# A change to a kernel

A Trainium2 kernel in raw Bass. Each change is traced through the code before it is run; then its result is given, and at the end why.

## The inputs

The reference program's inputs, by name, type and shape:

~~~text
x: float32 [8, 256, 256]
ctx_1024: float32 [8, 256, 256]
g_xattn: float32 [1]
g_ffn: float32 [1]
L0_xattn_Wq: float32 [256, 256]
L0_xattn_Wk: float32 [256, 256]
L0_xattn_Wv: float32 [256, 256]
L0_ffn_clip_x: float32 [1]
L0_ffn_clip_down: float32 [1]
L0_ffn_w_gate: float32 [704, 256]
L0_ffn_w_up: float32 [704, 256]
L0_ffn_w_down: float32 [256, 704]
~~~

## The kernel

This version passes the check below. Parts that the changes do not touch are left out, as marked.

~~~python
from contextlib import ExitStack
import concourse.bass as bass
from concourse import mybir
P = 128
F32 = mybir.dt.float32
BF16 = mybir.dt.bfloat16
I16 = mybir.dt.int16
ALU = mybir.AluOpType
ACT = mybir.ActivationFunctionType
AX = mybir.AxisListType
QMAX = 127.0
LN_EPS = 1e-5
MASKED = -1e30
def at_least(engine, sem, value):
    if not isinstance(value, int) or value > 0:
        engine.wait_ge(sem, value)
def wait_alone(engine, sem, value, met):
    if not isinstance(value, int):
        engine.wait_ge(*met)
    engine.wait_ge(sem, value)
def gated_block(nc, x, ctx_in, g_xattn, g_ffn, Wq, Wk, Wv, clip_x, clip_down, w_gate, w_up, w_down, out):
    B, S, D = x.shape
    I = w_gate.shape[0]
    KT = D // P
    QT = S // P
    NT = B * QT
    HALF = B * S // 2
    CH = 512
    FULL = I // P
    REST = I - FULL * P
    SLOTS = FULL + 1
    assert S == 256 and D == 256 and REST == P // 2 and B % 2 == 0 and HALF == 2 * CH
    STEPS = NT // 2
# ... lines 34 to 37 left out
    with ExitStack() as stack:
        def sb(name, shape, dt=F32):
            return stack.enter_context(nc.sbuf_tensor(name, shape, dt))
        def sem(name):
            return stack.enter_context(nc.semaphore(name))
# ... lines 43 to 46 left out
        wv_sb = sb("wv_sb", [P, KT, D])
        wgu = sb("wgu", [P, SLOTS, 2, D])
        wd = sb("wd", [P, KT, SLOTS * P])
        scalars = sb("scalars", [P, 4])
        tanh_g = sb("tanh_g", [P, 2])
        exp_clip = sb("exp_clip", [P, 2])
# ... lines 53 to 58 left out
        ones = sb("ones", [P, P])
        minus_half = sb("minus_half", [P, QT])
        a_sb = sb("a_sb", [P, KT, D])
        wvT = sb("wvT", [P, KT, D])
# ... lines 63 to 83 left out
        wmax = sb("wmax", [P, SLOTS, 2])
        wscale = sb("wscale", [P, SLOTS, 2])
        winv = sb("winv", [P, SLOTS, 2])
        wgu_i16 = sb("wgu_i16", [P, 2, 2, D], I16)
        wgu_q = sb("wgu_q", [P, SLOTS, 2, D], BF16)
# ... lines 89 to 91 left out
        wd_i16 = sb("wd_i16", [P, KT, SLOTS * P], I16)
        wd_q = sb("wd_q", [P, KT, SLOTS * P], BF16)
        wguT = sb("wguT", [P, SLOTS, 2, KT, P], BF16)
        wdT = sb("wdT", [P, SLOTS, D], BF16)
        wd_diag = sb("wd_diag", [P, KT, P])
        wd_row = sb("wd_row", [P, D])
        col_max = sb("col_max", [P, 2])
        global_max = sb("global_max", [P, 2])
        act_scale = sb("act_scale", [P, 2])
        act_inv = sb("act_inv", [P, 2])
# ... lines 102 to 117 stand in the diff
            return ps[:, n, :].rearrange("p (t d) -> p t d", t=2)
        def x1_pair(c):
            return xs[:].rearrange("p (s c) d -> p s c d", s=2)[:, :, bass.ds(c, 1), :].rearrange(
                "p s c d -> p s (c d)")
        def ffn_pair(c):
# ... lines 123 to 134 stand in the diff
        clip_step = sem("clip_step")
        wv_tr = sem("wv_tr")
        a_mm = sem("a_mm")
        wvT_ready = sem("wvT_ready")
        a_ready = sem("a_ready")
# ... lines 140 to 157 left out
        x1_done = sem("x1_done")
        bn2_done = sem("bn2_done")
# ... lines 160 to 163 left out
        tr2_done = sem("tr2_done")
        xn2T_ready = sem("xn2T_ready")
        xmax_done = sem("xmax_done")
        wmax_done = sem("wmax_done")
        wscale_done = sem("wscale_done")
# ... lines 169 to 182 left out
        wd_row_ready = sem("wd_row_ready")
# ... lines 184 to 191 left out
        gate_done = [sem(f"gate_done{h}") for h in range(2)]
        up_done = [sem(f"up_done{h}") for h in range(2)]
        silu_warm = sem("silu_warm")
        silu_done = [sem(f"silu_done{h}") for h in range(2)]
        unit_scale_done = sem("unit_scale_done")
        up_out_done = sem("up_out_done")
        hid_done = [sem(f"hid_done{h}") for h in range(2)]
        hmax_done = sem("hmax_done")
        out_scale_done = sem("out_scale_done")
        hq_int_act = sem("hq_int_act")
        hq_int_dve = sem("hq_int_dve")
        hq_ready = sem("hq_ready")
        down_done = sem("down_done")
# ... lines 205 to 210 left out
        def _(sp):
            def load_x(b, j, p):
                at_least(sp, x_in[p], 16 * j)
                sp.dma_start(xs[:, bass.ds(QT * b, QT), :], x_tiles[:, bass.ds(QT * b, QT), :]).then_inc(x_in[p], 16)
            def load_ctx(b, j, p):
                at_least(sp, ctx_tr_done, b - 1)
                sp.dma_start(ctx_nat[p][:], ctx_tiles[:, bass.ds(QT * b, QT), :]).then_inc(c_in[p], 16)
            load_x(0, 0, 0)
# ... lines 219 to 224 stand in the diff
            for n, w in enumerate((w_gate, w_up)):
                sp.dma_start(wgu[:, 0:FULL, n, :],
                             w[0:FULL * P, :].rearrange("(t p) d -> p t d", p=P)).then_inc(wgu_in, 16)
                for q in range(2):
                    sp.dma_start(wgu[q * REST:(q + 1) * REST, FULL, n, :], w[FULL * P:I, :]).then_inc(wgu_in, 16)
            with sp.Fori(1, B // 2) as j:
# ... lines 231 to 233 left out
            def store(c):
                sp.dma_start(out_tiles[:, :, bass.ds(c, 1), :].rearrange("p s c d -> p s (c d)"),
                             x1_pair(c)).then_inc(stored, 16)
            with sp.Fori(0, STEPS - 1) as c:
                sp.wait_ge(res_done, c + 1)
                store(c)
            sp.wait_ge(last_res_done, 1)
            store(STEPS - 1)
# ... lines 242 to 257 stand in the diff
                nc.gpsimd.tensor_tensor(dst[p][:], var[p][:], minus_half[:], ALU.pow).then_inc(done, 1)
            rstd(0, 0, var1_done, var1, rstd1, rstd1_done)
            rstd(1, 1, var1_done, var1, rstd1, rstd1_done)
            with pool.Fori(0, B // 2 - 1) as j:
                for p in range(2):
                    b = 2 * j + p
                    rstd(b + 2, p, var1_done, var1, rstd1, rstd1_done)
# ... lines 265 to 283 stand in the diff
                    for t in range(QT):
# ... lines 285 to 290 stand in the diff
                    for t in range(QT):
                        last = nc.tensor.transpose(bank2(XT)[:, e, t * P:(t + 1) * P],
                                                   xn[p][:, t, e * P:(e + 1) * P], ident[:])
                last.then_inc(tr_done, 1)
            def project_queries(b, p):
                pe.wait_ge(xnT_ready, b + 1)
                at_least(pe, uT_ready, b)
                for f in range(KT):
                    for e in range(KT):
                        last = nc.tensor.matmul(bank2(U)[:, f, :], a_sb[:, e, f * P:(f + 1) * P], xnT[p][:, e, :],
                                                start=(e == 0), stop=(e == KT - 1))
                last.then_inc(u_done, 1)
            def scores(b, p):
                pe.wait_ge(uT_ready, b + 1)
                pe.wait_ge(ctxT_ready, b + 1)
                at_least(pe, exp_done, b)
                for k, (c0, n) in enumerate(((0, S), (S, P))):
                    for f in range(KT):
                        nc.tensor.matmul(bank(SC)[:, c0:c0 + n], ctxT[p][:, f, k * P:(k + 1) * P],
                                         uT[p][:, f, k * P:S], start=(f == 0), stop=False)
                    last = nc.tensor.matmul(bank(SC)[:, c0:c0 + P], ident_bf[:], causal[:], start=False, stop=True)
                last.then_inc(scores_done, 1)
            def values(b, p):
                pe.wait_ge(ctxT_ready, b + 1)
                at_least(pe, vh_ready, b)
                for k in range(QT):
                    for e in range(KT):
                        last = nc.tensor.matmul(bank2(VH)[:, k, :], ctxT[p][:, e, k * P:(k + 1) * P], wvT[:, e, :],
                                                start=(e == 0), stop=(e == KT - 1))
                last.then_inc(vh_done, 1)
            def attend(b, p):
                pe.wait_ge(exp_done, b + 1)
                pe.wait_ge(vh_ready, b + 1)
                nc.tensor.matmul(bank2(OUT)[:, 0, :], probs0[p][:, 0:P], vh[p][:, 0, :], start=True, stop=True)
                nc.tensor.matmul(bank2(OUT)[:, 1, :], probs0[p][:, P:S], vh[p][:, 0, :], start=True, stop=False)
                nc.tensor.matmul(bank2(OUT)[:, 1, :], probs1[p][:], vh[p][:, 1, :], start=False,
                                 stop=True).then_inc(attn_done, 1)
            def transposes2(b, p):
                pe.wait_ge(xn2_ready, b + 1)
                for e in range(KT):
                    for t in range(QT):
# ... lines 332 to 355 stand in the diff
            with pe.Fori(0, B // 2 - 1) as j:
                for p in range(2):
# ... lines 358 to 364 stand in the diff
            def turn_gate_up(n, bk):
                view = ps[:, bk, :].bitcast(BF16).rearrange("p (s n k i) -> p s n k i", s=2, n=2, k=KT)
                for s in range(2):
                    for g in range(2):
                        for k in range(KT):
# ... lines 370 to 387 stand in the diff
                    for t in range(KT):
                        last = nc.tensor.transpose(view[:, s, t * P:(t + 1) * P], wd_q[:, t, i0:i0 + P], ident_bf[:])
                last.then_inc(wd_tr, 1)
# ... lines 391 to 396 stand in the diff
                pe.wait_ge(col_max_done, n + 1)
                nc.tensor.matmul(bank(bk)[:, 0:P], col_max[:, n:n + 1].to_broadcast([P, P]), ident[:], start=True,
                                 stop=True).then_inc(max_spread, 1)
            spread_max(0, OUT)
            pe.wait_ge(wguT_ready, 3)
            pe.wait_ge(wd_row_ready, 1)
            pe.wait_ge(global_max_done, 1)
            pe.wait_ge(wdT_ready, 2)
            pe.wait_ge(xn2T_ready, B)
            def gate_banks_read(half):
                return silu_done[half]
            def up_banks_read(half):
                return hid_done[0] if half == 0 else up_out_done
            def hidden(i, half):
                for g, (read, done) in enumerate(((gate_banks_read(half), gate_done[half]),
                                                  (up_banks_read(half), up_done[half]))):
                    at_least(pe, read, i)
                    for c in range(2):
                        if isinstance(i, int) and g == 0:
                            pe.wait_ge(xq_ready, 2 * half + c + 1)
                        for k in range(KT):
                            col = (2 * half + c) * CH
                            last = nc.tensor.matmul(
                                bank(4 * half + 2 * g + c),
                                wguT[:, bass.ds(i, 1), g, k, :].rearrange("p s i -> p (s i)"),
                                xq[:, k, col:col + CH], start=(k == 0), stop=(k == KT - 1))
                    last.then_inc(done, 1)
            for half in range(2):
                hidden(0, half)
# ... lines 426 to 441 stand in the diff
                pe.wait_ge(hq_ready, c + 1)
                at_least(pe, ffn_done, c - 1)
                for half in range(2):
                    dst = bank(2 * p + half)[:, 0:D]
                    for i in range(FULL):
                        nc.tensor.matmul(dst, hq[p][:, 2 * i + half, :], wdT[:, i, :], start=(i == 0), stop=False)
                    rows = slice(half * REST, (half + 1) * REST)
                    last = nc.tensor.matmul(dst, hq[p][rows, 2 * FULL, :], wdT[rows, FULL, :], start=False, stop=True)
                last.then_inc(down_done, 1)
            for p in range(2):
                down(p, p)
            with pe.Fori(1, STEPS // 2) as k:
                for p in range(2):
                    down(2 * k + p, p)
        @block.scalar
        def _(act):
# ... lines 458 to 466 stand in the diff
            def ctxT_out(b, p):
                act.wait_ge(ctx_tr_done, b + 1)
                nc.scalar.copy(ctxT[p][:], bank2(CT)).then_inc(ctxT_ready, 1)
            def uT_out(b, p):
                act.wait_ge(u_done, b + 1)
                nc.scalar.copy(uT[p][:], bank2(U)).then_inc(uT_ready, 1)
            def exponentials(b, p):
                act.wait_ge(max_done, b + 1)
                nc.scalar.activation(probs0[p][:], bank(SC)[:, 0:S], ACT.Exp, bias=neg_max[p][:, 0:1],
                                     accum_out=row_sum[p][:, 0:1])
                nc.scalar.activation(probs1[p][:], bank(SC)[:, S:S + P], ACT.Exp, bias=neg_max[p][:, 1:2],
                                     accum_out=row_sum[p][:, 1:2]).then_inc(exp_done, 1)
            def values_out(b, p):
                act.wait_ge(vh_done, b + 1)
                act.wait_ge(inv_sum_done, b + 1)
                for k in range(QT):
                    last = nc.scalar.activation(vh[p][:, k, :], bank2(VH)[:, k, :], ACT.Copy,
# ... lines 484 to 490 stand in the diff
                for g in range(2):
                    last = nc.scalar.activation(wgu_i16[:, p, g, :],
# ... lines 493 to 586 stand in the diff
                wait_alone(dve, x_in[p], 16 * (j + 1), (x_in[p], 16))
                for t in range(QT):
                    last = nc.vector.bn_stats(bn1[:, t, :],
                                              xs[:, bass.ds(QT * b + t, 1), :].rearrange("p t d -> p (t d)"))
# ... lines 591 to 597 left out
            def apply1(b, p):
                dve.wait_ge(rstd1_done, b + 1)
                at_least(dve, tr_done, b - 1)
                for t in range(QT):
                    last = nc.vector.tensor_scalar(xn[p][:, t, :],
                                                   xs[:, bass.ds(QT * b + t, 1), :].rearrange("p t d -> p (t d)"),
                                                   mv1[p][:, t, 0:1], rstd1[p][:, t:t + 1], ALU.subtract, ALU.mult)
                last.then_inc(xn_ready, 1)
            def row_max(b, p):
                dve.wait_ge(scores_done, b + 1)
                nc.vector.tensor_reduce(neg_max[p][:, 0:1], bank(SC)[:, 0:S], AX.X, ALU.max, negate=True)
                nc.vector.tensor_reduce(neg_max[p][:, 1:2], bank(SC)[:, S:S + P], AX.X, ALU.max,
                                        negate=True).then_inc(max_done, 1)
            def invert_sum(b, p):
                dve.wait_ge(exp_done, b + 1)
                nc.vector.reciprocal(inv_sum[p][:], row_sum[p][:]).then_inc(inv_sum_done, 1)
            def residual(b):
                dve.wait_ge(attn_done, b + 1)
                rows = xs[:, bass.ds(QT * b, QT), :]
                nc.vector.tensor_tensor(rows, bank2(OUT), rows, ALU.add).then_inc(x1_done, 1)
            def stats2(b, p):
                for t in range(QT):
                    last = nc.vector.bn_stats(bn2[:, t, :],
                                              xs[:, bass.ds(QT * b + t, 1), :].rearrange("p t d -> p (t d)"))
                last.then_inc(bn2_done, 1)
            def variance2(b, p):
                for t in range(QT):
                    last = nc.vector.bn_aggr(mv2[p][:, t, :], bn2[:, t, :])
                last.then_inc(mv2_done, 1)
                dve.wait_ge(mv2_done, b + 1)
                nc.vector.tensor_scalar(var2[p][:], mv2[p][:, :, 1], LN_EPS, None, ALU.add).then_inc(var2_done, 1)
            def apply2(b, p):
                dve.wait_ge(rstd2_done, b + 1)
                for t in range(QT):
                    last = nc.vector.tensor_scalar(xn2[p][:, t, :],
                                                   xs[:, bass.ds(QT * b + t, 1), :].rearrange("p t d -> p (t d)"),
                                                   mv2[p][:, t, 0:1], rstd2[p][:, t:t + 1], ALU.subtract, ALU.mult)
                last.then_inc(xn2_ready, 1)
            def largest2(b, p):
                dve.wait_ge(xn2_ready, b + 1)
                nc.vector.tensor_reduce(xmax[:, bass.ds(b, 1)], xn2[p][:].rearrange("p t d -> p (t d)"), AX.X,
                                        ALU.max, apply_absolute_value=True).then_inc(xmax_done, 1)
            def slot(t, s):
                return t[:, bass.ds(s, 1), :].rearrange("p s n -> p (s n)")
            def weight_max(s):
                nc.vector.tensor_reduce(slot(wmax, s), wgu[:, bass.ds(s, 1), :, :].rearrange("p s n d -> p (s n) d"),
                                        AX.X, ALU.max, apply_absolute_value=True).then_inc(wmax_done, 1)
            def weight_scale(s):
                dve.wait_ge(wmax_done, s + 1)
                nc.vector.tensor_scalar(slot(wscale, s), slot(wmax, s), 1.0 / QMAX, None,
                                        ALU.mult).then_inc(wscale_done, 1)
            def weight_inverse(s):
                nc.vector.reciprocal(slot(winv, s), slot(wscale, s)).then_inc(winv_done, 1)
            def weight_to_bf16(s, p):
                dve.wait_ge(wint_done, s + 1)
                nc.vector.tensor_scalar(wgu_q[:, bass.ds(s, 1), :, :].rearrange("p s n d -> p (s n d)"),
                                        wgu_i16[:, p, :, :].rearrange("p n d -> p (n d)"), 0.0, None,
                                        ALU.add).then_inc(wgu_q_done, 1)
# ... lines 656 to 660 left out
            dve.wait_ge(exp_clip_done, 1)
            nc.vector.tensor_scalar(one_exp[:], exp_clip[:], 1.0, None, ALU.add).then_inc(clip_step, 1)
# ... lines 663 to 665 left out
            nc.vector.tensor_scalar(clip_scale[:], sig_clip[:], 1.0 / QMAX, None, ALU.mult).then_inc(clip_step, 1)
            dve.wait_ge(wd_in, 16 * 2)
            nc.vector.tensor_reduce(wdmax[:], wd[:], AX.X, ALU.max, apply_absolute_value=True).then_inc(wdmax_done, 1)
            dve.wait_ge(wdmax_done, 1)
            nc.vector.tensor_scalar(wdscale[:], wdmax[:], 1.0 / QMAX, None, ALU.mult).then_inc(wdscale_done, 1)
# ... lines 671 to 673 left out
            for t in range(KT):
                last = nc.vector.tensor_scalar(wd_diag[:, t, :], ident[:], wdscale[:, t:t + 1], None, ALU.mult)
            last.then_inc(wd_diag_done, 1)
            invert_sum(0, 0)
            dve.wait_ge(wgu_in, 16 * 6)
            with dve.Fori(0, B // 2 - 1) as j:
                for p in range(2):
                    b = 2 * j + p
                    weight_max(b)
                    stats1(b + 2, j + 1, p)
# ... lines 684 to 719 stand in the diff
                nc.vector.tensor_reduce(col_max[:, n:n + 1], parts, AX.X, ALU.max).then_inc(col_max_done, 1)
                dve.wait_ge(max_spread, n + 1)
                nc.vector.tensor_reduce(global_max[:, n:n + 1], bank(bk)[:, 0:P], AX.X, ALU.max).then_inc(
                    global_max_done, 1)
                dve.wait_ge(global_max_done, n + 1)
                dve.wait_ge(clip_step, 3)
                nc.vector.tensor_scalar(act_scale[:, n:n + 1], global_max[:, n:n + 1], clip_scale[:, n:n + 1], None,
                                        ALU.mult).then_inc(act_scale_done, 1)
                dve.wait_ge(act_scale_done, n + 1)
                nc.vector.reciprocal(act_inv[:, n:n + 1], act_scale[:, n:n + 1]).then_inc(act_inv_done, 1)
            global_scale(0, OUT, xmax[:], xmax_done, B)
            dve.wait_ge(act_inv_done, 1)
            dve.wait_ge(xn2T_ready, B)
            for c in (0, 1, 2, 3):
                cols = (slice(None), slice(None), slice(c * CH, (c + 1) * CH))
                if c % 2 == 0:
                    nc.vector.tensor_scalar(xq_i16[cols], xn2T[cols], act_inv[:, 0:1], None, ALU.mult).then_inc(
                        xq_int_done[0], 1)
                dve.wait_ge(xq_int_done[c % 2], c // 2 + 1)
                nc.vector.tensor_scalar(xq[cols], xq_i16[cols], QMAX, -QMAX - 1, ALU.min, ALU.max).then_inc(
                    xq_ready, 1)
                if c == 0:
                    nc.vector.tensor_scalar(gu_scale[:], wscale[:], act_scale[:, 0:1], None, ALU.mult).then_inc(
                        gu_scale_done, 1)
            def product(i):
                dve.wait_ge(up_done[0], i + 1)
                dve.wait_ge(silu_done[0], i + 1)
# ... lines 747 to 753 stand in the diff
                n = 2 * i + half
                nc.vector.tensor_reduce(hmax[:, bass.ds(n, 1)],
                                        hid[:, bass.ds(n, 1), :].rearrange("p s n -> p (s n)"), AX.X, ALU.max,
                                        apply_absolute_value=True).then_inc(hmax_done, 1)
            dve.wait_ge(gu_scale_done, 1)
            product(0)
# ... lines 760 to 780 stand in the diff
                    hq_ready, 1)
            def scale_out(c, p):
                dve.wait_ge(down_done, c + 1)
                for half in range(2):
# ... lines 785 to 804 stand in the diff
    import numpy as np
    import concourse.bacc as bacc
    from concourse.bass_utils import run_bass_kernel_spmd
# ... lines 808 to 818 left out
~~~

## The check

Each version is built for the chip and then run in the instruction-level simulator with its race detector on. The run must end, and the outputs must be finite and agree with the reference within bounds. A version can fail by a data race, a semaphore race, a deadlock, NaN or inf, wrong values, a read of memory that it has not written, or a refusal by the build. The simulator fills memory that was never written with NaN and refuses most reads of bytes that still belong to an earlier tile.

## Change 1, to the kernel above

~~~diff
--- before.py
+++ after.py
@@ -102,16 +102,18 @@
         gu_scale = sb("gu_scale", [P, SLOTS, 2])
         xq_i16 = sb("xq_i16", [P, KT, B * S], I16)
         xq = sb("xq", [P, KT, B * S], BF16)
-        silu = [sb(f"silu{p}", [P, HALF]) for p in range(2)]
-        unit_scale = sb("unit_scale", [P, 2])
+        silu0 = sb("silu0", [P, HALF])
+        wgu_space = wgu[:].rearrange("p s n d -> p (s n d)")
+        silu1 = [wgu_space[:, p * HALF:(p + 1) * HALF] for p in range(2)]
+        unit_scale = [sb(f"unit_scale{p}", [P, 2]) for p in range(2)]
         hid = sb("hid", [P, 2 * FULL + 1, HALF])
-        hmax = sb("hmax", [P, 2 * FULL + 1])
+        hmax = sb("hmax", [P, 2 * FULL + 2])
         out_scale = sb("out_scale", [P, D])
-        up_sb = sb("up_sb", [P, HALF])
+        up_sb = [wgu_space[:, 2 * HALF:3 * HALF], sb("up_sb1", [P, HALF])]
         hq_i16 = [sb(f"hq_i16_{p}", [P, 2 * FULL + 1, P], I16) for p in range(2)]
         hq = [sb(f"hq{p}", [P, 2 * FULL + 1, P], BF16) for p in range(2)]
         ps = stack.enter_context(nc.psum_tensor("ps", [P, 8, CH], F32))
-        XT, CT, U, SC, VH, OUT, X2T, MISC = range(8)
+        XT, CT, U, SC, VH, OUT, X2T, WV = range(8)
         def bank(n):
             return ps[:, n, :]
         def bank2(n):
@@ -123,12 +125,14 @@
             return xn2T[:, :, bass.ds(c * D, D)]
         qk_in = sem("qk_in")
         wv_in = sem("wv_in")
-        scalars_in = sem("scalars_in")
+        gains_in = sem("gains_in")
+        clips_in = sem("clips_in")
         x_in = [sem(f"x_in{p}") for p in range(2)]
         c_in = [sem(f"c_in{p}") for p in range(2)]
         wgu_in = sem("wgu_in")
         wd_in = sem("wd_in")
         zeroed = sem("zeroed")
+        ones_set = sem("ones_set")
         consts = sem("consts")
         tanh_done = sem("tanh_done")
         exp_clip_done = sem("exp_clip_done")
@@ -219,6 +223,9 @@
             sp.dma_start(wk_sb[:], Wk.rearrange("(t p) d -> p t d", p=P)).then_inc(qk_in, 16)
             load_x(1, 0, 1)
             load_ctx(1, 0, 1)
+            for n, s in ((2, clip_x), (3, clip_down)):
+                sp.dma_start(scalars[:, n:n + 1], s.rearrange("(a b) -> a b", a=1).to_broadcast([P, 1])).then_inc(
+                    clips_in, 16)
             wd_rows = w_down.rearrange("(t p) i -> p t i", p=P)
             sp.dma_start(wd[:, :, 0:I], wd_rows).then_inc(wd_in, 16)
             sp.dma_start(wd[:, :, I:SLOTS * P], wd_rows[:, :, FULL * P:I]).then_inc(wd_in, 16)
@@ -242,16 +249,16 @@
             sp.wait_ge(stored, 16 * STEPS)
         @block.gpsimd
         def _(pool):
+            nc.gpsimd.memset(ones[:], 1.0).then_inc(ones_set, 1)
             nc.gpsimd.memset(ident[:], 0.0).then_inc(zeroed, 1)
             nc.gpsimd.memset(causal[:], 0.0).then_inc(zeroed, 1)
             nc.gpsimd.memset(minus_half[:], -0.5).then_inc(consts, 1)
-            nc.gpsimd.memset(ones[:], 1.0).then_inc(consts, 1)
             pool.wait_ge(zeroed, 2)
             nc.gpsimd.affine_select(out=ident[:], in_=ident[:], compare_op=ALU.not_equal, fill=1.0, base=0,
                                     pattern=[[-1, P]], channel_multiplier=1).then_inc(consts, 1)
             nc.gpsimd.affine_select(out=causal[:], in_=causal[:], compare_op=ALU.is_ge, fill=MASKED, base=0,
                                     pattern=[[1, P]], channel_multiplier=-1).then_inc(consts, 1)
-            pool.wait_ge(consts, 4)
+            pool.wait_ge(consts, 3)
             nc.gpsimd.tensor_copy(ident_bf[:], ident[:]).then_inc(consts, 1)
             def rstd(b, p, var_done, var, dst, done):
                 pool.wait_ge(var_done, b + 1)
@@ -265,19 +272,21 @@
                     rstd(b, p, var2_done, var2, rstd2, rstd2_done)
             rstd(B - 2, 0, var2_done, var2, rstd2, rstd2_done)
             rstd(B - 1, 1, var2_done, var2, rstd2, rstd2_done)
-            def product(i):
+            def product(i, p):
                 pool.wait_ge(silu_done[1], i + 1)
                 pool.wait_ge(up_out_done, i + 1)
-                nc.gpsimd.tensor_tensor(hid[:, bass.ds(2 * i + 1, 1), :].rearrange("p s n -> p (s n)"), up_sb[:],
-                                        silu[1][:], ALU.mult).then_inc(hid_done[1], 1)
-            with pool.Fori(0, FULL) as i:
-                product(i)
+                nc.gpsimd.tensor_tensor(hid[:, bass.ds(2 * i + 1, 1), :].rearrange("p s n -> p (s n)"), up_sb[p][:],
+                                        silu1[p][:], ALU.mult).then_inc(hid_done[1], 1)
+            product(0, 0)
+            with pool.Fori(0, FULL // 2) as k:
+                product(2 * k + 1, 1)
+                product(2 * k + 2, 0)
             with pool.Fori(0, STEPS - 1) as c:
                 pool.wait_ge(ffn_done, c + 1)
                 nc.gpsimd.tensor_tensor(x1_pair(c), ffn_pair(c), x1_pair(c), ALU.add).then_inc(res_done, 1)
         @block.tensor
         def _(pe):
-            def transposes(b, j, p):
+            def transpose_ctx(b, j, p):
                 pe.wait_ge(c_in[p], 16 * (j + 1))
                 at_least(pe, ctxT_ready, b)
                 for e in range(KT):
@@ -285,6 +294,7 @@
                         last = nc.tensor.transpose(bank2(CT)[:, e, t * P:(t + 1) * P],
                                                    ctx_nat[p][:, t, e * P:(e + 1) * P], ident[:])
                 last.then_inc(ctx_tr_done, 1)
+            def transpose_xn(b, p):
                 pe.wait_ge(xn_ready, b + 1)
                 at_least(pe, xnT_ready, b)
                 for e in range(KT):
@@ -332,24 +342,29 @@
                         last = nc.tensor.transpose(bank2(X2T)[:, e, t * P:(t + 1) * P],
                                                    xn2[p][:, t, e * P:(e + 1) * P], ident[:])
                 last.then_inc(tr2_done, 1)
-            pe.wait_ge(consts, 5)
-            transposes(0, 0, 0)
+            pe.wait_ge(ones_set, 1)
+            for _ in range(WARM_UP):
+                nc.tensor.matmul(bank(OUT)[:, 0:P], ones[:], ones[:], start=True, stop=True)
+            pe.wait_ge(consts, 4)
+            transpose_ctx(0, 0, 0)
             pe.wait_ge(qk_in, 16 * 2)
             for e in range(KT):
                 for h in range(KT):
                     last = nc.tensor.matmul(bank2(U)[:, e, :], wq_sb[:, h, e * P:(e + 1) * P], wk_sb[:, h, :],
                                             start=(h == 0), stop=(h == KT - 1))
             last.then_inc(a_mm, 1)
-            pe.wait_ge(a_ready, 1)
-            project_queries(0, 0)
+            transpose_xn(0, 0)
             pe.wait_ge(wv_in, 16)
             for h in range(KT):
                 for e in range(KT):
-                    last = nc.tensor.transpose(bank2(MISC)[:, e, h * P:(h + 1) * P], wv_sb[:, h, e * P:(e + 1) * P],
+                    last = nc.tensor.transpose(bank2(WV)[:, e, h * P:(h + 1) * P], wv_sb[:, h, e * P:(e + 1) * P],
                                                ident[:])
             last.then_inc(wv_tr, 1)
+            pe.wait_ge(a_ready, 1)
+            project_queries(0, 0)
+            transpose_ctx(1, 0, 1)
+            transpose_xn(1, 1)
             scores(0, 0)
-            transposes(1, 0, 1)
             pe.wait_ge(wvT_ready, 1)
             values(0, 0)
             project_queries(1, 1)
@@ -358,7 +373,8 @@
                     b = 2 * j + p
                     attend(b, p)
                     scores(b + 1, 1 - p)
-                    transposes(b + 2, j + 1, p)
+                    transpose_ctx(b + 2, j + 1, p)
+                    transpose_xn(b + 2, p)
                     values(b + 1, 1 - p)
                     project_queries(b + 2, p)
                     transposes2(b, p)
@@ -370,18 +386,16 @@
                             last = nc.tensor.transpose(view[:, s, g, k, :],
                                                        wgu_q[:, 2 * n + s, g, k * P:(k + 1) * P], ident_bf[:])
                 last.then_inc(wgu_tr, 1)
-            attend(B - 2, 0)
             scores(B - 1, 1)
             values(B - 1, 1)
+            attend(B - 2, 0)
+            pe.wait_ge(x1_done, B - 1)
+            attend(B - 1, 1)
             pe.wait_ge(wgu_q_done, SLOTS)
-            turn_gate_up(0, XT)
-            turn_gate_up(1, CT)
-            attend(B - 1, 1)
-            turn_gate_up(2, U)
-            pe.wait_ge(xn2T_ready, B - 2)
-            transposes2(B - 2, 0)
+            for n, bk in enumerate((XT, CT, U)):
+                turn_gate_up(n, bk)
             pe.wait_ge(wd_q_done, 1)
-            for n, bk in enumerate((SC, MISC)):
+            for n, bk in enumerate((SC, WV)):
                 view = ps[:, bk, :].bitcast(BF16)[:, 0:3 * D].rearrange("p (s h) -> p s h", s=3)
                 for s in range(3):
                     i0 = (3 * n + s) * P
@@ -391,6 +405,7 @@
             pe.wait_ge(wd_diag_done, 1)
             nc.tensor.matmul(bank(VH)[:, 0:D], ones[:], wd_diag[:].rearrange("p t i -> p (t i)"), start=True,
                              stop=True).then_inc(wd_row_mm, 1)
+            transposes2(B - 2, 0)
             pe.wait_ge(xn2T_ready, B - 1)
             transposes2(B - 1, 1)
             def spread_max(n, bk):
@@ -426,16 +441,17 @@
             with pe.Fori(1, FULL) as i:
                 for half in range(2):
                     hidden(i, half)
-            for g, (read, done) in enumerate(((gate_banks_read(0), gate_done[0]), (up_banks_read(0), up_done[0]))):
-                pe.wait_ge(read, FULL)
-                for c in range(2):
+            pe.wait_ge(silu_done[0], FULL)
+            pe.wait_ge(hid_done[0], FULL)
+            for c in range(2):
+                for g, done in enumerate((gate_done[0], up_done[0])):
                     for half in range(2):
                         rows = slice(half * REST, (half + 1) * REST)
                         for k in range(KT):
                             col = (2 * half + c) * CH
                             last = nc.tensor.matmul(ps[rows, 2 * g + c, :], wguT[:, FULL, g, k, rows],
                                                     xq[:, k, col:col + CH], start=(k == 0), stop=(k == KT - 1))
-                last.then_inc(done, 1)
+                    last.then_inc(done, 1)
             pe.wait_ge(up_out_done, FULL)
             spread_max(1, 7)
             def down(c, p):
@@ -458,9 +474,9 @@
             act.dma_start(ctx_nat[0][:], ctx_tiles[:, 0:QT, :]).then_inc(c_in[0], 16)
             act.dma_start(wq_sb[:], Wq.rearrange("(t p) d -> p t d", p=P)).then_inc(qk_in, 16)
             act.dma_start(wv_sb[:], Wv.rearrange("(t p) d -> p t d", p=P)).then_inc(wv_in, 16)
-            for n, s in enumerate((g_xattn, g_ffn, clip_x, clip_down)):
+            for n, s in enumerate((g_xattn, g_ffn)):
                 act.dma_start(scalars[:, n:n + 1], s.rearrange("(a b) -> a b", a=1).to_broadcast([P, 1])).then_inc(
-                    scalars_in, 16)
+                    gains_in, 16)
             def xnT_out(b, p):
                 act.wait_ge(tr_done, b + 1)
                 nc.scalar.copy(xnT[p][:], bank2(XT)).then_inc(xnT_ready, 1)
@@ -484,7 +500,7 @@
                                                 scale=inv_sum[p][:, k:k + 1])
                 last.then_inc(vh_ready, 1)
             def xn2T_out(b, p):
-                wait_alone(act, tr2_done, b + 1, (scalars_in, 16))
+                wait_alone(act, tr2_done, b + 1, (tanh_done, 1))
                 nc.scalar.copy(xn2T[:, :, bass.ds(b * S, S)], bank2(X2T)).then_inc(xn2T_ready, 1)
             def weight_ints(s, p):
                 act.wait_ge(winv_done, s + 1)
@@ -493,94 +509,104 @@
                                                 wgu[:, bass.ds(s, 1), g, :].rearrange("p s d -> p (s d)"), ACT.Copy,
                                                 scale=winv[:, bass.ds(s, 1), g])
                 last.then_inc(wint_done, 1)
-            act.wait_ge(scalars_in, 16 * 4)
-            nc.scalar.activation(tanh_g[:], scalars[:, 0:2], ACT.Tanh).then_inc(tanh_done, 1)
-            nc.scalar.activation(exp_clip[:], scalars[:, 2:4], ACT.Exp, scale=-1.0).then_inc(exp_clip_done, 1)
             ctxT_out(0, 0)
-            xnT_out(0, 0)
             act.wait_ge(a_mm, 1)
             nc.scalar.activation(a_sb[:], bank2(U), ACT.Copy, scale=SCORE_SCALE).then_inc(a_ready, 1)
-            uT_out(0, 0)
+            xnT_out(0, 0)
+            act.wait_ge(gains_in, 16 * 2)
+            nc.scalar.activation(tanh_g[:], scalars[:, 0:2], ACT.Tanh).then_inc(tanh_done, 1)
             act.wait_ge(wv_tr, 1)
             act.wait_ge(tanh_done, 1)
-            nc.scalar.activation(wvT[:], bank2(MISC), ACT.Copy, scale=tanh_g[:, 0:1]).then_inc(wvT_ready, 1)
+            nc.scalar.activation(wvT[:], bank2(WV), ACT.Copy, scale=tanh_g[:, 0:1]).then_inc(wvT_ready, 1)
+            uT_out(0, 0)
             ctxT_out(1, 1)
             xnT_out(1, 1)
+            act.wait_ge(clips_in, 16 * 2)
+            nc.scalar.activation(exp_clip[:], scalars[:, 2:4], ACT.Exp, scale=-1.0).then_inc(exp_clip_done, 1)
             exponentials(0, 0)
             values_out(0, 0)
+            uT_out(1, 1)
             act.wait_ge(wdinv_done, 1)
             for t in range(KT):
                 nc.scalar.activation(wd_i16[:, t, :], wd[:, t, :], ACT.Copy, scale=wdinv[:, t:t + 1]).then_inc(
                     wdint_done, 1)
-            uT_out(1, 1)
             with act.Fori(0, B // 2 - 1) as j:
                 for p in range(2):
                     b = 2 * j + p
+                    weight_ints(b, p)
                     exponentials(b + 1, 1 - p)
+                    ctxT_out(b + 2, p)
                     xnT_out(b + 2, p)
-                    ctxT_out(b + 2, p)
                     values_out(b + 1, 1 - p)
-                    weight_ints(b, p)
                     uT_out(b + 2, p)
                     xn2T_out(b, p)
             exponentials(B - 1, 1)
             values_out(B - 1, 1)
-            nc.scalar.activation(silu[0][:, 0:1], scalars[:, 0:1], ACT.Silu).then_inc(silu_warm, 1)
+            nc.scalar.activation(silu0[:, 0:1], scalars[:, 0:1], ACT.Silu).then_inc(silu_warm, 1)
             for n, bk in enumerate((XT, CT, U)):
                 act.wait_ge(wgu_tr, n + 1)
                 nc.scalar.copy(wguT[:, 2 * n:2 * n + 2].rearrange("p s n k i -> p (s n k i)"),
                                ps[:, bk, :].bitcast(BF16)).then_inc(wguT_ready, 1)
-            xn2T_out(B - 2, 0)
-            for n, bk in enumerate((SC, MISC)):
+            for n, bk in enumerate((SC, WV)):
                 act.wait_ge(wd_tr, n + 1)
                 nc.scalar.copy(wdT[:, 3 * n:3 * n + 3, :].rearrange("p s h -> p (s h)"),
                                ps[:, bk, :].bitcast(BF16)[:, 0:3 * D]).then_inc(wdT_ready, 1)
             act.wait_ge(wd_row_mm, 1)
             nc.scalar.copy(wd_row[:], bank(VH)[:, 0:D]).then_inc(wd_row_ready, 1)
+            xn2T_out(B - 2, 0)
             xn2T_out(B - 1, 1)
             act.wait_ge(act_inv_done, 1)
             for c in (1, 3):
                 act.wait_ge(xn2T_ready, B)
                 nc.scalar.activation(xq_i16[:, :, c * CH:(c + 1) * CH], xn2T[:, :, c * CH:(c + 1) * CH], ACT.Copy,
                                      scale=act_inv[:, 0:1]).then_inc(xq_int_done[1], 1)
-            def copy_scales(i):
-                at_least(act, up_out_done, i)
-                nc.scalar.copy(unit_scale[:], gu_scale[:, bass.ds(i, 1), :].rearrange("p s n -> p (s n)")).then_inc(
+            def copy_scales(i, p):
+                nc.scalar.copy(unit_scale[p][:], gu_scale[:, bass.ds(i, 1), :].rearrange("p s n -> p (s n)")).then_inc(
                     unit_scale_done, 1)
-            def silu_unit(i, half):
+            def silu_unit(i, half, p):
                 act.wait_ge(gate_done[half], i + 1)
-                at_least(act, hid_done[half], i)
                 if half == 0:
+                    at_least(act, hid_done[0], i)
                     act.wait_ge(unit_scale_done, i + 1)
-                nc.scalar.activation(silu[half][:], ps[:, 4 * half:4 * half + 2, :].rearrange("p c n -> p (c n)"),
-                                     ACT.Silu, scale=unit_scale[:, 0:1]).then_inc(silu_done[half], 1)
-            def up_out(i):
+                    dst = silu0
+                else:
+                    at_least(act, hmax_done, 2 * i - 1)
+                    at_least(act, up_out_done, i)
+                    dst = silu1[p]
+                nc.scalar.activation(dst[:], ps[:, 4 * half:4 * half + 2, :].rearrange("p c n -> p (c n)"),
+                                     ACT.Silu, scale=unit_scale[p][:, 0:1]).then_inc(silu_done[half], 1)
+            def up_out(i, p):
                 act.wait_ge(up_done[1], i + 1)
-                nc.scalar.activation(up_sb[:], ps[:, 6:8, :].rearrange("p c n -> p (c n)"), ACT.Copy,
-                                     scale=unit_scale[:, 1:2]).then_inc(up_out_done, 1)
+                nc.scalar.activation(up_sb[p][:], ps[:, 6:8, :].rearrange("p c n -> p (c n)"), ACT.Copy,
+                                     scale=unit_scale[p][:, 1:2]).then_inc(up_out_done, 1)
+            def evacuate_tile(i, p):
+                silu_unit(i, 0, p)
+                silu_unit(i, 1, p)
+                copy_scales(i + 1, 1 - p)
+                up_out(i, p)
             act.wait_ge(gu_scale_done, 1)
             act.wait_ge(silu_warm, 1)
-            copy_scales(0)
-            silu_unit(0, 0)
-            silu_unit(0, 1)
-            up_out(0)
-            with act.Fori(1, FULL) as i:
-                copy_scales(i)
-                silu_unit(i, 0)
-                silu_unit(i, 1)
-                up_out(i)
-            copy_scales(FULL)
-            silu_unit(FULL, 0)
+            copy_scales(0, 0)
+            evacuate_tile(0, 0)
+            with act.Fori(0, FULL // 2) as k:
+                evacuate_tile(2 * k + 1, 1)
+                evacuate_tile(2 * k + 2, 0)
+            act.wait_ge(hid_done[0], FULL)
+            act.wait_ge(unit_scale_done, SLOTS)
+            for c in range(2):
+                act.wait_ge(gate_done[0], FULL + c + 1)
+                nc.scalar.activation(silu0[:, c * CH:(c + 1) * CH], bank(c), ACT.Silu,
+                                     scale=unit_scale[1][:, 0:1]).then_inc(silu_done[0], 1)
             act.wait_ge(act_inv_done, 2)
-            def hidden_ints(c, p):
+            def hidden_ints(c, p, slots):
                 at_least(act, hq_ready, c - 1)
-                nc.scalar.activation(hq_i16[p][:, 0:ACT_SLOTS, :], hid[:, 0:ACT_SLOTS, bass.ds(c * P, P)], ACT.Copy,
+                nc.scalar.activation(hq_i16[p][:, 0:slots, :], hid[:, 0:slots, bass.ds(c * P, P)], ACT.Copy,
                                      scale=act_inv[:, 1:2]).then_inc(hq_int_act, 1)
-            for p in range(2):
-                hidden_ints(p, p)
+            hidden_ints(0, 0, FIRST_ACT_SLOTS)
+            hidden_ints(1, 1, ACT_SLOTS)
             with act.Fori(1, STEPS // 2) as k:
                 for p in range(2):
-                    hidden_ints(2 * k + p, p)
+                    hidden_ints(2 * k + p, p, ACT_SLOTS)
         @block.vector
         def _(dve):
             def stats1(b, j, p):
@@ -684,36 +710,32 @@
                     dve.wait_ge(bn1_done, b + 3)
                     weight_scale(b)
                     variance1(b + 2, p)
+                    dve.wait_ge(wscale_done, b + 1)
                     residual(b)
+                    weight_inverse(b)
                     apply1(b + 2, p)
                     dve.wait_ge(x1_done, b + 1)
                     row_max(b + 1, 1 - p)
                     stats2(b, p)
-                    dve.wait_ge(wscale_done, b + 1)
-                    weight_inverse(b)
                     dve.wait_ge(bn2_done, b + 1)
+                    weight_to_bf16(b, p)
+                    variance2(b, p)
                     invert_sum(b + 1, 1 - p)
-                    variance2(b, p)
                     apply2(b, p)
-                    weight_to_bf16(b, p)
                     largest2(b, p)
-            residual(B - 2)
-            dve.wait_ge(x1_done, B - 1)
             row_max(B - 1, 1)
-            stats2(B - 2, 0)
-            dve.wait_ge(bn2_done, B - 1)
-            invert_sum(B - 1, 1)
-            variance2(B - 2, 0)
             dve.wait_ge(wdint_done, KT)
             nc.vector.tensor_copy(wd_q[:], wd_i16[:]).then_inc(wd_q_done, 1)
+            invert_sum(B - 1, 1)
+            for b, p in ((B - 2, 0), (B - 1, 1)):
+                residual(b)
+                dve.wait_ge(x1_done, b + 1)
+                stats2(b, p)
+                dve.wait_ge(bn2_done, b + 1)
+                variance2(b, p)
             apply2(B - 2, 0)
+            apply2(B - 1, 1)
             largest2(B - 2, 0)
-            residual(B - 1)
-            dve.wait_ge(x1_done, B)
-            stats2(B - 1, 1)
-            dve.wait_ge(bn2_done, B)
-            variance2(B - 1, 1)
-            apply2(B - 1, 1)
             largest2(B - 1, 1)
             def global_scale(n, bk, parts, parts_done, count):
                 dve.wait_ge(parts_done, count)
@@ -747,7 +769,7 @@
                 nc.vector.scalar_tensor_tensor(
                     out=hid[:, bass.ds(2 * i, 1), :].rearrange("p s n -> p (s n)"),
                     in0=ps[:, 2:4, :].rearrange("p c n -> p (c n)"),
-                    scalar=gu_scale[:, bass.ds(i, 1), 1], in1=silu[0][:], op0=ALU.mult,
+                    scalar=gu_scale[:, bass.ds(i, 1), 1], in1=silu0[:], op0=ALU.mult,
                     op1=ALU.mult).then_inc(hid_done[0], 1)
             def largest_hidden(i, half):
                 dve.wait_ge(hid_done[half], i + 1)
@@ -760,21 +782,27 @@
             largest_hidden(0, 0)
             with dve.Fori(1, FULL) as i:
                 product(i)
+                largest_hidden(i, 0)
                 largest_hidden(i - 1, 1)
-                largest_hidden(i, 0)
-            product(FULL)
-            largest_hidden(FULL - 1, 1)
-            largest_hidden(FULL, 0)
-            global_scale(1, 7, hmax[:], hmax_done, 2 * FULL + 1)
-            dve.wait_ge(wd_row_ready, 1)
-            dve.wait_ge(tanh_done, 1)
-            nc.vector.tensor_scalar(out_scale[:], wd_row[:], act_scale[:, 1:2], tanh_g[:, 1:2], ALU.mult,
-                                    ALU.mult).then_inc(out_scale_done, 1)
+            for c in range(2):
+                cols = slice(c * CH, (c + 1) * CH)
+                dve.wait_ge(up_done[0], FULL + c + 1)
+                dve.wait_ge(silu_done[0], FULL + c + 1)
+                nc.vector.scalar_tensor_tensor(out=hid[:, 2 * FULL, cols], in0=bank(2 + c),
+                                               scalar=gu_scale[:, FULL, 1:2], in1=silu0[:, cols], op0=ALU.mult,
+                                               op1=ALU.mult).then_inc(hid_done[0], 1)
+                if c == 0:
+                    largest_hidden(FULL - 1, 1)
+                dve.wait_ge(hid_done[0], FULL + c + 1)
+                nc.vector.tensor_reduce(hmax[:, 2 * FULL + c:2 * FULL + c + 1], hid[:, 2 * FULL, cols], AX.X, ALU.max,
+                                        apply_absolute_value=True).then_inc(hmax_done, 1)
+            global_scale(1, 7, hmax[:], hmax_done, 2 * FULL + 2)
             dve.wait_ge(act_inv_done, 2)
-            def hidden_ints(c, p):
-                at_least(dve, down_done, c - 1)
-                nc.vector.tensor_scalar(hq_i16[p][:, ACT_SLOTS:, :], hid[:, ACT_SLOTS:, bass.ds(c * P, P)],
+            def hidden_ints(c, p, first_slot):
+                at_least(dve, hq_ready, c - 1)
+                nc.vector.tensor_scalar(hq_i16[p][:, first_slot:, :], hid[:, first_slot:, bass.ds(c * P, P)],
                                         act_inv[:, 1:2], None, ALU.mult).then_inc(hq_int_dve, 1)
+            def clip_hidden(c, p):
                 dve.wait_ge(hq_int_dve, c + 1)
                 dve.wait_ge(hq_int_act, c + 1)
                 nc.vector.tensor_scalar(hq[p][:], hq_i16[p][:], QMAX, -QMAX - 1, ALU.min, ALU.max).then_inc(
@@ -785,20 +813,36 @@
                     last = nc.vector.tensor_tensor(ffn_pair(c)[:, half, :], bank(2 * p + half)[:, 0:D],
                                                    out_scale[:], ALU.mult)
                 last.then_inc(ffn_done, 1)
+            hidden_ints(0, 0, FIRST_ACT_SLOTS)
+            hidden_ints(1, 1, ACT_SLOTS)
+            clip_hidden(0, 0)
+            dve.wait_ge(wd_row_ready, 1)
+            dve.wait_ge(tanh_done, 1)
+            nc.vector.tensor_scalar(out_scale[:], wd_row[:], act_scale[:, 1:2], tanh_g[:, 1:2], ALU.mult,
+                                    ALU.mult).then_inc(out_scale_done, 1)
+            hidden_ints(2, 0, ACT_SLOTS)
+            clip_hidden(1, 1)
             dve.wait_ge(out_scale_done, 1)
-            hidden_ints(0, 0)
-            hidden_ints(1, 1)
             scale_out(0, 0)
-            with dve.Fori(1, STEPS // 2) as k:
-                hidden_ints(2 * k, 0)
+            with dve.Fori(1, STEPS // 2 - 1) as k:
+                hidden_ints(2 * k + 1, 1, ACT_SLOTS)
+                clip_hidden(2 * k, 0)
                 scale_out(2 * k - 1, 1)
-                hidden_ints(2 * k + 1, 1)
+                hidden_ints(2 * k + 2, 0, ACT_SLOTS)
+                clip_hidden(2 * k + 1, 1)
                 scale_out(2 * k, 0)
+            hidden_ints(STEPS - 1, 1, ACT_SLOTS)
+            clip_hidden(STEPS - 2, 0)
+            scale_out(STEPS - 3, 1)
+            clip_hidden(STEPS - 1, 1)
+            scale_out(STEPS - 2, 0)
             scale_out(STEPS - 1, 1)
             dve.wait_ge(ffn_done, STEPS)
             nc.vector.tensor_tensor(x1_pair(STEPS - 1), ffn_pair(STEPS - 1), x1_pair(STEPS - 1),
                                     ALU.add).then_inc(last_res_done, 1)
-ACT_SLOTS = 7
+WARM_UP = 7
+ACT_SLOTS = 9
+FIRST_ACT_SLOTS = 6
 _INS = ["x", "ctx_1024", "g_xattn", "g_ffn", "L0_xattn_Wq", "L0_xattn_Wk", "L0_xattn_Wv", "L0_ffn_clip_x",
         "L0_ffn_clip_down", "L0_ffn_w_gate", "L0_ffn_w_up", "L0_ffn_w_down"]
 def kernel(**inputs):
~~~

### Trace

1. The diff in order.
- Buffers: `silu0`; `silu1[0..1]` and `up_sb[0]` become views of `wgu`; two `unit_scale`; `hmax` gains a column; MISC is renamed WV.
- Semaphores: `scalars_in` splits into `gains_in` and `clips_in`; `ones_set` is new; `consts` ends at 4.
- SP: the clip loads move to it.
- Pool: `ones` first; `product(i, p)` peeled by pairs.
- PE: warm-up into OUT, split transposes, new prologue and tail order, last hidden tile in two chunks.
- ACT: new prologue, loop and tail order; `evacuate_tile`; chunked last Silu; variable slot split.
- DVE: new loop and tail order, chunked last product, pipelined quantisation.

2. Sizes. Three gate/up banks hold two slots each, so SLOTS=6 and FULL=5. HALF=1024 and S=256 give B=8, STEPS=8. `wgu` has 6*2*256=3072 columns, exactly three HALF views. Separate SBUF use falls by 4 KiB. The `[P, N]` fp32 views are legal for ACT and Pool.

3. Are weights still being read when `silu1` or `up_sb[0]` is written? DVE's `weight_max(5)` precedes `winv_done` 6, which ACT waits for in `weight_ints(5)`. ACT's own reads lead through `wint_done`, `wgu_q_done` and `wgu_tr` back to ACT before evacuation. DVE's `wgu_in` wait covers the loads. This alias closes.

4. Constants and scalars. Pool increments `consts` by minus_half, ident and causal, waits 3, then the bf16 copy makes 4; PE waits 4. Warm-up waits `ones_set`, writes OUT, and `attend(0)` later overwrites with `start=True` on the same engine. Two DMAs bring `gains_in` to 32 before Tanh, and two bring `clips_in` to 32 before Exp. `wait_alone` now uses `tanh_done`, already waited for by ACT.

5. Can the prologue stall? PE runs ctx0, A, xn0, wv, q0, ctx1, xn1, scores0. ACT runs ctxT0, a_sb, xnT0, Tanh, wvT, uT0, ctxT1, xnT1, exp_clip. Each ACT wait on PE is met by an earlier PE group. PE `transpose_xn(1, 1)` needs `xn_ready` 2 before scores(0). DVE lines 656 to 660 and 671 to 673 are left out, so whether `apply1(1)` precedes `exp_clip_done` and `row_max(0)` cannot be read; no printed line puts it later.

6. Loop trip b=0. ACT first waits `winv_done` 1. DVE reaches `weight_inverse(0)` after `residual(0)`, needing `attn_done` 1. PE's attend(0) needs exp 0 and vh 0, both issued before ACT's loop, and `project_queries(1)` needs only xnT 2 and uT 1. No cycle. DVE then applies 2, takes row_max(1), runs `weight_to_bf16(0)` with `wint_done` 1 already due, and inverts sum 1 before ACT's `values_out(1)`. Trip 3 has the same relations: `uT_out(4)` came in trip 2 and scores(4) can run. At b=5, weights finish at six slots.

7. Loop reuse. `wgu_i16[p]` is rewritten after `winv_done` b+1, issued behind DVE's `weight_to_bf16(b-2)`. The Trainium skill's PSUM page states that ScalarE and VectorE queues are strict FIFO, so the later increment covers the earlier read. `wscale_done` b+1 is waited for ahead of the reciprocal. `bn2_done` still separates stats2 from variance2.

8. PE tail. The explicit `xn2T_ready` B-2 wait is gone before `transposes2(B-2, 0)`. Can X2T still be read by `xn2T_out(5)`? attend(7) waits `exp_done` 8, whose ACT instruction follows `xn2T_out(5)`. Closed. OUT: attend(7) waits `x1_done` 7, so residual(6) has read. XT, CT and U were released by xnT, ctxT and uT waits; SC by exp 8, VH by vh 8, WV by wvT.

9. DVE tail. row_max(7) meets scores(7), which PE issues first. invert_sum(7) precedes residual(6); values_out(7) can finish and attend(7) follows. variance2(6) waits its mv2 result before stats2(7) rewrites `bn2`. The xn2 buffers differ by parity, and their old transposes precede attends 6 and 7. ACT's order of wguT, wdT, wd_row, xn2T(6), xn2T(7) matches PE's.

10. Evacuation, by hand. hmax counts: (0,0)=1; i=1 gives (1,0)=2, (0,1)=3; i=2 gives 4, 5; i=3 gives 6, 7; i=4 gives 8, 9. ACT `silu_unit(i,1)` waits 2i-1: i=2 waits 3, so largest(0,1) and hence Pool product(0) are finished; i=4 waits 7, covering product(2). That protects both `silu1[p]` and `up_sb[p]`. i=0 and 1 use fresh buffers. The needed DVE work uses only earlier tiles, so no cycle.

11. `unit_scale`: `copy_scales(i+1, 1-p)` follows the `up_out_done` i wait inside `silu_unit(i,1)`, so up_out(i-1) has read that buffer. At i=0 it is fresh. Tile 4 copies scales for 5 into index 1; the count is 6=SLOTS, which ACT waits for.

12. Last tile. PE waits silu 5 and hid 5, then raises gate_done[0] and up_done[0] to 6 and 7 by chunk. Gate banks are 0, 1 and up banks 2, 3, so PE's chunk 1 shares no bank with readers of chunk 0. The Trainium skill's PSUM page makes distinct banks safe. ACT waits hid 5 before rewriting `silu0`. DVE waits 6 then 7, writes both halves of hid slot 10, waits before each reduction. hmax gets columns 9, 10, 11; count 9+1+2=12 matches the wait and width.

13. Down stage. Chunk 0 splits at 6 on both engines; all others at 9, of 11 slots. DVE ints(2) waits hq_ready 1, so clip(0) has read. Loop k=1: ints3, clip2, scale1, ints4, clip3, scale2. clip2 follows the down_done 1 wait in scale0, and clip3 follows scale1. k=2 reaches ints6, clip5, scale4. After it, ints7, clip6, scale5, clip7, scale6, scale7: eight of each. ACT ints(c) waits hq_ready c-1, already due. `out_scale_done` precedes scale0. Bank 7 for `spread_max(1, 7)` is free after up_out_done 5.

14. Forecast: the riskiest new access is the Silu write into the old weight space and its reuse by parity. `at_least(act, hmax_done, 2 * i - 1)` closes the reuse and the winv chain the first write. The left-out DVE prologue is the remaining doubt. A pass is expected.

Verdict before the run: it passes the check (chance of passing: 84 in 100).

### Result

The version passed the check.

## Why change 1 passed

A near version failed with a data race:

~~~text
RaceCondition: Single-core race (core 0)
WRITE(hq_i16_0) without proper synchronization with prior op READ(hq_i16_0) which is DVE instruction #222, but this WRITE is only synchronized with DVE instructions through #220.
Prior Instruction I-1349 : DVE TensorScalarPtr wait:S[hq_int_act]>=1 out=[dt.bfloat16@hq0_set:[[1408, 128], [1, 1408]]] in=[dt.int16@hq_i16_0_set:[[1408, 128], [1, 1408]], 127, -128] op0=AluOpType.min reverse0=False op1=AluOpType.max reverse1=False apply_transpose=False is_tensor_scalar_addr=False is_scalar_tensor_tensor=False is_tensor_tensor_scan=False negate_second_output=False  update:S[hq_ready]++1
[cut]
~~~

From that version to this one:

~~~diff
--- before.py
+++ after.py
@@ -800,4 +800,5 @@
             dve.wait_ge(act_inv_done, 2)
             def hidden_ints(c, p, first_slot):
+                at_least(dve, hq_ready, c - 1)
                 nc.vector.tensor_scalar(hq_i16[p][:, first_slot:, :], hid[:, first_slot:, bass.ds(c * P, P)],
                                         act_inv[:, 1:2], None, ALU.mult).then_inc(hq_int_dve, 1)
~~~

The easiest place to break is the new quantisation order on DVE. `hidden_ints(2, 0, ACT_SLOTS)` now comes before `clip_hidden(1, 1)` and `scale_out(0, 0)`. It rewrites `hq_i16[0]`, which `clip_hidden(0, 0)` reads shortly before, with only the `out_scale` instruction between them. The old `at_least(dve, down_done, c - 1)` is gone. `at_least(dve, hq_ready, c - 1)` takes its place: for c=2 it waits for `hq_ready` 1, which the clip raises on completion. For c=7 it waits for 6, raised by clip 5 on the same buffer.

The near version lacks only that line. Its message names a READ of `hq_i16_0` by DVE #222, the clip that waits `hq_int_act` at least 1 and updates `hq_ready`. The later WRITE is ordered with DVE only through #220. The writer is cut from the message; it is likely `hidden_ints(2, 0, ACT_SLOTS)`.

The deciding rule comes from the message: the detector wants a semaphore wait or an explicit drain between a DVE read and a later DVE overwrite of the same bytes, and queue order does not count. The Trainium skill's VectorE page says its DRAIN does not make a same-engine read-after-write safe; for this overwrite after a read it does not say.

Elsewhere, `at_least(act, hmax_done, 2 * i - 1)` guards the reuse of `silu1[p]` and `up_sb[p]`.

On a chip. No chip run of this version is shown, and a pass in the simulator leaves that open.

The trace in hindsight. The forecast was right. Step 13 decided it with "DVE ints(2) waits hq_ready 1, so clip(0) has read", exactly the order that the near version lacked. Recounted: hmax reaches 9 + 1 + 2 = 12, tile 4 waits `hmax_done` 7, the scale copies reach 6, and the down stage has eight calls of each kind. Step 5 left the hidden DVE prologue open; the pass settles that it does not stall in the simulator. Step 14 ranked the parity reuse of the old weight space as riskiest; the near run shows only the `hq_i16` reuse failing without its wait.

To carry over. When a software pipeline moves the rewrite of a double buffer ahead of the stage whose wait used to cover it, check that the writer's wait (or, on one engine, an explicit drain) covers the last reader's completion, even when both run on DVE.
